# A change to a kernel

A Trainium2 kernel in raw Bass. Each change is traced through the code before it is run; then its result is given, and at the end why.

## The inputs

The reference program's inputs, by name, type and shape:

~~~text
L0_attn_X: float32 [16, 512, 128]
L0_attn_Wq: float32 [128, 128]
L0_attn_bq: float32 [128]
L0_attn_Wk: float32 [128, 128]
L0_attn_bk: float32 [128]
L0_attn_Wv: float32 [128, 128]
L0_attn_bv: float32 [128]
L0_ffn_gate_weight: float32 [8, 128]
L0_ffn_gate_bias: float32 [8]
L0_ffn_up_weights: float32 [8, 64, 128]
L0_ffn_down_weights: float32 [8, 128, 64]
L0_ffn_shared_up_weight: float32 [256, 128]
L0_ffn_shared_down_weight: float32 [128, 256]
~~~

## The kernel

This version passes the check below. Lines that stand in the diff are not repeated here, as marked.

~~~python
from contextlib import ExitStack
import concourse.bass as bass
from concourse import mybir
ALU = mybir.AluOpType
ACT = mybir.ActivationFunctionType
# ... lines 6 to 17 stand in the diff
    NB = up.shape[1]
    NX = gateT.shape[1]
    SH = NB - 4
    GROUP = NX // 2
    SCALE = float(E) ** -0.5
    S_AT = [sum(T - P * i for i in range(j)) for j in range(NT + 1)]
    with ExitStack() as ctx:
        def sb(name, shape, dt=F32):
            return ctx.enter_context(nc.sbuf_tensor(name, shape, dt))
        def pb(name, cols=512):
            return ctx.enter_context(nc.psum_tensor(name, [P, cols], F32))
        def sem(name):
            return ctx.enter_context(nc.semaphore(name))
        def row(vector):
            return vector.rearrange("(a n) -> a n", a=1)
        def column(vector):
            return vector.rearrange("(p a) -> p a", a=1)
        def tokens(tensor, k):
            return tensor[bass.ds(k, 1)].rearrange("a (t p) e -> p (a t) e", p=P)
        wq_sb, wk_sb = sb("wq_sb", [P, E]), sb("wk_sb", [P, E])
        wvr = sb("wvr", [P, E + 1])
        bq_sb, bk_sb = sb("bq_sb", [P, 1]), sb("bk_sb", [P, 1])
        bq_wide = sb("bq_wide", [P, P])
        bvr = sb("bvr", [P, E + 1])
        m_sb = sb("m_sb", [P, E])
        c_sb = sb("c_sb", [P, 1])
        gate_sb = sb("gate_sb", [P, NX])
# ... lines 45 to 54 stand in the diff
        v_sb = sb("v_sb", [P, NT, E + 1])
        vn = sb("vn", [P, NT, E])
        probsT = sb("probsT", [P, S_AT[NT]])
        neg_max, shift = sb("neg_max", [P, NT]), sb("shift", [P, NT])
# ... lines 59 to 65 stand in the diff
        mean_var = [sb(f"mean_var{i}", [P, NT, 2]) for i in range(2)]
        neg_mean = [sb(f"neg_mean{i}", [P, NT]) for i in range(2)]
        var_eps = [sb(f"var_eps{i}", [P, NT]) for i in range(2)]
        rstd = [sb(f"rstd{i}", [P, NT]) for i in range(2)]
        exp_neg = sb("exp_neg", [P, NT, NX])
        one_plus = sb("one_plus", [P, NT, NX])
        score = sb("score", [P, NT, NX])
        biased = sb("biased", [P, NT, NX])
        pair_max, pair_min = sb("pair_max", [P, 2 * NT, 2]), sb("pair_min", [P, 2 * NT, 2])
        top1, low_max, high_min = sb("top1", [P, 2 * NT]), sb("low_max", [P, 2 * NT]), sb("high_min", [P, 2 * NT])
        top2 = sb("top2", [P, 2 * NT])
        group_score = sb("group_score", [P, NT, 2])
        group_mask = sb("group_mask", [P, NT, 2])
        masked = sb("masked", [P, NT, NX])
        diff = sb("diff", [P, NT, NX, NX])
        ahead = sb("ahead", [P, NT, NX, NX])
        rank = sb("rank", [P, NT, NX])
# ... lines 83 to 93 stand in the diff
        bank_h = [pb("bank_h0"), pb("bank_h1")]
        weights_in = sem("weights_in")
# ... lines 96 to 101 stand in the diff
        s_made, max_set, shift_set = sem("s_made"), sem("max_set"), sem("shift_set")
# ... lines 103 to 117 stand in the diff
                eng.wait_ge(signal, count)
        def after_alone(eng, signal, per, k, n):
            count = k * per + n
# ... lines 121 to 127 stand in the diff
            step(1, 1, 0)
            with eng.Fori(1, SEQ // 2) as turn:
                step(turn * 2, 0, turn)
                step(turn * 2 + 1, 1, turn)
            step(SEQ, 0, SEQ // 2, attention=False)
        block = ctx.enter_context(nc.Block())
        @block.sync
        def _(sp):
            sp.dma_start(wq_sb[:], Wq).then_inc(weights_in, 16)
            sp.dma_start(wk_sb[:], Wk).then_inc(weights_in, 16)
            sp.dma_start(bq_sb[:], column(bq)).then_inc(weights_in, 16)
            sp.dma_start(bk_sb[:], column(bk)).then_inc(weights_in, 16)
            sp.dma_start(xT[0][:], XT[0]).then_inc(xT_in[0], 16)
            sp.dma_start(wvr[:, 0:E], WvT).then_inc(weights_in, 16)
            sp.dma_start(bvr[:, 0:E], row(bv).to_broadcast([P, E])).then_inc(weights_in, 16)
            sp.dma_start(x_sb[0][:], tokens(X, 0)).then_inc(x_in[0], 16)
            sp.dma_start(gate_sb[:], gateT).then_inc(weights_in, 16)
            sp.dma_start(gbias[:], row(gate_bias).to_broadcast([P, NX])).then_inc(weights_in, 16)
            sp.dma_start(up_sb[:], up).then_inc(weights_in, 16)
            sp.dma_start(down_sb[:], down).then_inc(weights_in, 16)
            sp.dma_start(xT[1][:], XT[1]).then_inc(xT_in[1], 16)
            sp.dma_start(x_sb[1][:], tokens(X, 1)).then_inc(x_in[1], 16)
            def load(k, par):
                after(sp, s_made, NT, k - 2, NT)
                sp.dma_start(xT[par][:], XT[bass.ds(k, 1)].rearrange("a p t -> (a p) t")).then_inc(xT_in[par], 16)
                after(sp, y_set, 1, k - 2, 1)
                sp.dma_start(x_sb[par][:], tokens(X, k)).then_inc(x_in[par], 16)
            def store(k, par):
                after(sp, z_set, 1, k, 1)
                sp.dma_start(tokens(out, k), z_out[par][:]).then_inc(stored[par], 16)
            with sp.Fori(1, SEQ // 2) as turn:
                load(turn * 2, 0)
                store(turn * 2 - 2, 0)
                load(turn * 2 + 1, 1)
                store(turn * 2 - 1, 1)
            store(SEQ - 2, 0)
            store(SEQ - 1, 1)
            for par in range(2):
                sp.wait_ge(stored[par], 16 * (SEQ // 2))
        @block.gpsimd
        def _(pool):
# ... lines 169 to 220 stand in the diff
            act.wait_ge(setup_made, 1)
            act.mul(m_sb[:], bank_a[:, 0:E], SCALE)
            act.mul(c_sb[:], bank_a[:, E:E + 1], SCALE)
# ... lines 224 to 229 stand in the diff
                    n = T - P * j
                    after(act, shift_set, NT, k, j + 1)
                    after(act, o_made, 1, k, 0)
                    act.activation(probsT[:, S_AT[j]:S_AT[j] + n], bank_s[j % 2][:, 0:n], ACT.Exp,
# ... lines 234 to 275 stand in the diff
                    links[0] += 1
                    instruction.then_inc(route, 1)
                    after(dve, route, ROUTE, m, links[0])
                after(dve, exp_neg_set, 1, m, 1)
                link(dve.tensor_scalar(one_plus[:], exp_neg[:], 1.0, None, ALU.add))
                link(dve.reciprocal(score[:], one_plus[:]))
                link(dve.tensor_tensor(biased[:], score[:], gbias[:].unsqueeze(1).to_broadcast([P, NT, NX]), ALU.add))
                fours = biased[:].rearrange("p t (g i) -> p (t g) i", i=GROUP)
                dve.tensor_tensor(pair_max[:], fours[:, :, 0:2], fours[:, :, 2:4], ALU.max)
                link(dve.tensor_tensor(pair_min[:], fours[:, :, 0:2], fours[:, :, 2:4], ALU.min))
                dve.tensor_tensor(top1[:], pair_max[:, :, 0], pair_max[:, :, 1], ALU.max)
                dve.tensor_tensor(low_max[:], pair_max[:, :, 0], pair_max[:, :, 1], ALU.min)
                link(dve.tensor_tensor(high_min[:], pair_min[:, :, 0], pair_min[:, :, 1], ALU.max))
                link(dve.tensor_tensor(top2[:], low_max[:], high_min[:], ALU.max))
                link(dve.tensor_tensor(group_score[:].rearrange("p t g -> p (t g)"), top1[:], top2[:], ALU.add))
                dve.tensor_tensor(group_mask[:, :, 0], group_score[:, :, 0], group_score[:, :, 1], ALU.is_ge)
                link(dve.tensor_tensor(group_mask[:, :, 1], group_score[:, :, 0], group_score[:, :, 1], ALU.is_lt))
                link(dve.tensor_tensor(masked[:].rearrange("p t (g i) -> p (t g) i", i=GROUP), fours,
                                       group_mask[:].rearrange("p t g -> p (t g)").unsqueeze(2).to_broadcast([P, 2 * NT, GROUP]),
                                       ALU.mult))
                link(dve.tensor_tensor(diff[:], masked[:].unsqueeze(2).to_broadcast([P, NT, NX, NX]),
                                       masked[:].unsqueeze(3).to_broadcast([P, NT, NX, NX]), ALU.subtract))
                link(dve.tensor_tensor(ahead[:].rearrange("p t e j -> p t (e j)"), diff[:].rearrange("p t e j -> p t (e j)"),
                                       tie[:].rearrange("p e j -> p (e j)").unsqueeze(1).to_broadcast([P, NT, NX * NX]), ALU.is_ge))
                link(dve.tensor_reduce(rank[:], ahead[:], AX.X, ALU.add))
                link(dve.scalar_tensor_tensor(out=chosen[:], in0=rank[:], scalar=2.0, in1=score[:], op0=ALU.is_lt, op1=ALU.mult))
# ... lines 302 to 316 stand in the diff
                        after(dve, rootT_kept, 1, m, 1)
                        dve.scalar_tensor_tensor(out=g_sb[b % 2][:], in0=bank_h[b % 2][:], scalar=0.0, in1=rootT[:],
                                                 op0=ALU.max, op1=ALU.mult).then_inc(g_set, 1)
                def values(n, bank):
                    after(dve, v_made, 2, k, n + 1)
                    after(dve, v_scaled, 1, k, 0)
                    dve.tensor_tensor(v_sb[:, 2 * n:2 * n + 2, :], bank[:, 0:2 * (E + 1)].rearrange("p (t e) -> p t e", t=2),
                                      bvr[:].unsqueeze(1).to_broadcast([P, 2, E + 1]), ALU.add).then_inc(v_kept, 1)
                def key_shift(j):
                    after(dve, s_made, NT, k, j + 1)
                    dve.reduce_max(neg_max[:, j:j + 1], bank_s[j % 2][:, 0:T - P * j], AX.X, negate=True).then_inc(max_set, 1)
                    after(dve, max_set, NT, k, j + 1)
                    after(dve, v_kept, 2, k, j // 2 + 1)
                    dve.tensor_scalar(shift[:, j:j + 1], neg_max[:, j:j + 1], v_sb[:, j, E:E + 1], v_sb[:, j, E:E + 1],
                                      ALU.subtract, ALU.add).then_inc(shift_set, 1)
                def token_stats(seq, src, n, bn, done):
                    for t in range(NT):
                        last = dve.bn_stats(stats[n][:, t, :], src[:, t, :])
                    last.then_inc(bn, 1)
                    after_alone(dve, bn, 1, seq, 1)
# ... lines 337 to 377 stand in the diff
            pe.wait_ge(weights_in, 16 * 10)
            pe.wait_ge(bq_spread, 1)
            pe.matmul(bank_a[:, 0:E], wk_sb[:], wq_sb[:], start=True, stop=True)
            pe.matmul(bank_a[:, E:E + 1], wq_sb[:], bk_sb[:], start=True, stop=True)
# ... lines 382 to 400 stand in the diff
                        tile = 2 * n + t
                        last = pe.matmul(bank[:, t * (E + 1):(t + 1) * (E + 1)], xT[par][:, tile * P:(tile + 1) * P], wvr[:],
                                         start=True, stop=True)
                    last.then_inc(v_made, 1)
                def scores(j):
                    n = T - P * j
                    after(pe, exp_done, NT, k, j - 1)
                    pe.matmul(bank_s[j % 2][:, 0:n], wT[:, j * P:(j + 1) * P], xT[par][:, j * P:T], start=True, stop=False,
# ... lines 409 to 449 stand in the diff
                            last = pe.matmul(bank_o[:, t * E:(t + 1) * E], probsT[:, at:at + P], vn[:, j, :],
# ... lines 451 to 477 stand in the diff
    import concourse.bacc as bacc
    from concourse.bass_utils import run_bass_kernel_spmd
    a = {name: np.asarray(value) for name, value in inputs.items()}
    X = a["L0_attn_X"]
    seq, t, e = X.shape
    routed_up, routed_down = a["L0_ffn_up_weights"], a["L0_ffn_down_weights"]
    nx, width, h = routed_up.shape
    share = P // nx
    shared_up, shared_down = a["L0_ffn_shared_up_weight"], a["L0_ffn_shared_down_weight"]
    up = np.concatenate([
        shared_up.reshape(-1, P, h).transpose(2, 0, 1),
        routed_up.reshape(nx, width // share, share, h).transpose(3, 1, 0, 2).reshape(h, width // share, P)], 1)
    down = np.concatenate([
        shared_down.reshape(h, -1, P).transpose(2, 1, 0),
        routed_down.reshape(nx, h, width // share, share).transpose(0, 3, 2, 1).reshape(P, width // share, h)], 1)
    arrays = {
        "X": X, "XT": X.transpose(0, 2, 1), "Wq": a["L0_attn_Wq"], "Wk": a["L0_attn_Wk"], "WvT": a["L0_attn_Wv"].T,
        "bq": a["L0_attn_bq"], "bk": a["L0_attn_bk"], "bv": a["L0_attn_bv"], "gateT": a["L0_ffn_gate_weight"].T,
        "gate_bias": a["L0_ffn_gate_bias"], "up": up, "down": down,
    }
    arrays = {name: np.ascontiguousarray(value) for name, value in arrays.items()}
    nc = bacc.Bacc("TRN2", target_bir_lowering=False, num_devices=1)
    args = {name: nc.dram_tensor(name, value.shape, F32, kind="ExternalInput").ap() for name, value in arrays.items()}
    args["out"] = nc.dram_tensor("out", X.shape, F32, kind="ExternalOutput").ap()
    layer_program(nc, **args)
    return run_bass_kernel_spmd(nc, [arrays], core_ids=[0]).results[0]["out"]
~~~

## The check

Each version is built for the chip and then run in the instruction-level simulator with its race detector on. The run must end, and the outputs must be finite and agree with the reference within bounds. A version can fail by a data race, a semaphore race, a deadlock, NaN or inf, wrong values, a read of memory that it has not written, or a refusal by the build. The simulator fills memory that was never written with NaN and refuses most reads of bytes that still belong to an earlier tile.

## Change 1, to the kernel above

~~~diff
--- before.py
+++ after.py
@@ -6,12 +6,19 @@
 AX = mybir.AxisListType
 F32 = mybir.dt.float32
 BF16 = mybir.dt.bfloat16
+F16 = mybir.dt.float16
+I32 = mybir.dt.int32
 P = 128
 EPS_LN = 1e-5
 EPS_TOPK = 1e-20
 ROUTED_SCALE = 2.5
 MASKED = -1e30
 SMALLEST = 1.17549435e-38
+EXPONENT_BITS = 0x7F800000
+WEIGHT_FLOOR = 1e-18
+UNIT_FLOOR = 1e-30
+RMAX = bass.bass_isa.ReduceOp.max
+HI, LO = 0, 1
 def layer_program(nc, X, XT, Wq, Wk, WvT, bq, bk, bv, gateT, gate_bias, up, down, out):
     SEQ, T, E = X.shape
     NT = T // P
@@ -45,10 +52,17 @@
         gbias = sb("gbias", [P, NX])
         up_sb = sb("up_sb", [P, NB, P])
         down_sb = sb("down_sb", [P, NB, E])
+        gate_parts = sb("gate_parts", [P, 2, NX], F16)
+        up_parts = sb("up_parts", [P, 2, NB, P], F16)
+        down_parts = sb("down_parts", [P, 2, NB, E], F16)
+        largest, largest_all = sb("largest", [P, 3]), sb("largest_all", [P, 3])
+        floor2, over2 = sb("floor2", [P, 3]), sb("over2", [P, 3])
+        neg_gate_unit, up_unit2, ffn_unit = sb("neg_gate_unit", [P, 1]), sb("up_unit2", [P, 1]), sb("ffn_unit", [P, 1])
         ident = sb("ident", [P, P])
         ident16, mask16 = sb("ident16", [P, P], BF16), sb("mask16", [P, P], BF16)
         tie = sb("tie", [P, NX, NX])
-        half, minus_half = sb("half", [P, NT * NX]), sb("minus_half", [P, NT])
+        minus_half, eps_ln = sb("minus_half", [P, NT]), sb("eps_ln", [P, NT])
+        weight_floor = sb("weight_floor", [P, 1])
         x_sb = [sb(f"x_sb{i}", [P, NT, E]) for i in range(2)]
         xT = [sb(f"xT{i}", [P, T]) for i in range(2)]
         wT = sb("wT", [P, T])
@@ -59,7 +73,7 @@
         prob_sum, prob_inv = sb("prob_sum", [P, NT]), sb("prob_inv", [P, NT])
         y_sb = sb("y_sb", [P, NT, E])
         x1 = [sb(f"x1_{i}", [P, NT, E]) for i in range(2)]
-        x1T = sb("x1T", [P, T])
+        x1T = sb("x1T", [P, 2, T], F16)
         z_sb = sb("z_sb", [P, NT, E])
         z_out = [sb(f"z_out{i}", [P, NT, E]) for i in range(2)]
         stats = [sb(f"stats{i}", [P, NT, 6]) for i in range(2)]
@@ -83,11 +97,14 @@
         chosen = sb("chosen", [P, NT, NX])
         weight_sum, weight_den, weight_inv = sb("weight_sum", [P, NT]), sb("weight_den", [P, NT]), sb("weight_inv", [P, NT])
         weight = sb("weight", [P, NT, NX])
+        log_weight, root_guess = sb("log_weight", [P, NT, NX]), sb("root_guess", [P, NT, NX])
+        guess2, newton = sb("guess2", [P, NT, NX]), sb("newton", [P, NT, NX])
+        guess_weight = sb("guess_weight", [P, NT, NX])
         root = sb("root", [P, NT, NX])
-        root_wide = sb("root_wide", [P, NT, NX, P // NX])
         rootT = sb("rootT", [P, T])
         g_sb = [sb(f"g_sb{i}", [P, T]) for i in range(2)]
-        r2 = [sb(f"r2_{i}", [P, T]) for i in range(3)]
+        r2_sb = [sb(f"r2_sb{i}", [P, T]) for i in range(2)]
+        r2 = [sb(f"r2_{i}", [P, 2, T], F16) for i in range(3)]
         bank_a, bank_b = pb("bank_a"), pb("bank_b")
         bank_s = [pb("bank_s0"), pb("bank_s1")]
         bank_o, bank_y = pb("bank_o"), pb("bank_y")
@@ -96,6 +113,7 @@
         x_in = [sem(f"x_in{i}") for i in range(2)]
         xT_in = [sem(f"xT_in{i}") for i in range(2)]
         stored = [sem(f"stored{i}") for i in range(2)]
+        parts_set, largest_set = sem("parts_set"), sem("largest_set")
         pool_const, bq_spread, setup_made, setup_kept = sem("pool_const"), sem("bq_spread"), sem("setup_made"), sem("setup_kept")
         w_made, w_kept = sem("w_made"), sem("w_kept")
         v_made, v_kept, v_scaled = sem("v_made"), sem("v_kept"), sem("v_scaled")
@@ -103,15 +121,18 @@
         exp_done, inv_set, o_made = sem("exp_done"), sem("inv_set"), sem("o_made")
         y_set, y_bn = sem("y_set"), sem("y_bn")
         y_stats, y_scale, x1_set = sem("y_stats"), sem("y_scale"), sem("x1_set")
-        x1T_made, x1T_kept = sem("x1T_made"), sem("x1T_kept")
+        x1T_made, x1T_hi, x1T_lo = sem("x1T_made"), sem("x1T_hi"), sem("x1T_lo")
         logits_made, exp_neg_set = sem("logits_made"), sem("exp_neg_set")
         route, weight_set = sem("route"), sem("weight_set")
-        root_set, root_spread = sem("root_set"), sem("root_spread")
+        log_set, guess_set, root_set = sem("log_set"), sem("guess_set"), sem("root_set")
         rootT_made, rootT_kept = sem("rootT_made"), sem("rootT_kept")
-        h_made, g_set, r2_set, down_done = sem("h_made"), sem("g_set"), sem("r2_set"), sem("down_done")
+        h_made, g_set, r2_square = sem("h_made"), sem("g_set"), sem("r2_square")
+        r2_hi, r2_lo, down_done = sem("r2_hi"), sem("r2_lo"), sem("down_done")
         z_sum, z_bn = sem("z_sum"), sem("z_bn")
         z_stats, z_scale, z_set = sem("z_stats"), sem("z_scale"), sem("z_set")
+        PARTS = 13
         ROUTE = 16
+        PRODUCTS = ((HI, HI), (LO, HI), (HI, LO))
         def after(eng, signal, per, k, n):
             count = k * per + n
             if not isinstance(count, int) or count > 0:
@@ -121,7 +142,7 @@
             if not isinstance(count, int):
                 count = eng.lower_val(count)
             if not isinstance(count, int) or count > 0:
-                eng.wait_ge(pool_const, 9)
+                eng.wait_ge(pool_const, 8)
                 eng.wait_ge(signal, count)
         def run(eng, step):
             step(0, 0, 0, experts=False)
@@ -169,52 +190,48 @@
             pool.memset(ident[:], 0.0).then_inc(pool_const, 1)
             pool.memset(mask16[:], 0.0).then_inc(pool_const, 1)
             pool.memset(tie[:], SMALLEST).then_inc(pool_const, 1)
-            pool.memset(half[:], 0.5).then_inc(pool_const, 1)
-            pool.memset(minus_half[:], -0.5).then_inc(pool_const, 1)
-            pool.wait_ge(pool_const, 5)
+            pool.memset(minus_half[:], -0.5)
+            pool.memset(eps_ln[:], EPS_LN).then_inc(pool_const, 1)
+            pool.wait_ge(pool_const, 4)
             pool.affine_select(out=ident[:], in_=ident[:], compare_op=ALU.not_equal, fill=1.0, base=0,
                                pattern=[[-1, P]], channel_multiplier=1).then_inc(pool_const, 1)
             pool.affine_select(out=mask16[:], in_=mask16[:], compare_op=ALU.is_ge, fill=MASKED, base=0,
                                pattern=[[1, P]], channel_multiplier=-1).then_inc(pool_const, 1)
             pool.affine_select(out=tie[:], in_=tie[:], compare_op=ALU.is_ge, fill=0.0, base=0,
                                pattern=[[-1, NX], [1, NX]], channel_multiplier=0).then_inc(pool_const, 1)
-            pool.wait_ge(pool_const, 8)
+            pool.wait_ge(pool_const, 7)
             pool.tensor_copy(ident16[:], ident[:]).then_inc(pool_const, 1)
-            def normalise(k, n, src, dst, scale_set, done):
-                pool.tensor_scalar(neg_mean[n][:], mean_var[n][:, :, 0], -1.0, 0.0, ALU.mult, ALU.add)
-                pool.tensor_scalar(var_eps[n][:], mean_var[n][:, :, 1], 1.0, EPS_LN, ALU.mult, ALU.add)\
-                    .then_inc(scale_set, 1)
+            pool.wait_ge(largest_set, 1)
+            pool.partition_all_reduce(largest_all[:], largest[:], P, RMAX).then_inc(largest_set, 1)
+            def token_scale(k, n, stats_set, scale_set, normalised):
+                after(pool, stats_set, 1, k, 1)
+                after(pool, normalised, 1, k, 0)
+                pool.tensor_tensor(var_eps[n][:], mean_var[n][:, :, 1], eps_ln[:], ALU.add).then_inc(scale_set, 1)
                 after(pool, scale_set, 2, k, 1)
                 pool.tensor_tensor(rstd[n][:], var_eps[n][:], minus_half[:], ALU.pow).then_inc(scale_set, 1)
-                after_alone(pool, scale_set, 2, k, 2)
-                for t in range(NT):
-                    last = pool.tensor_scalar(dst[:, t, :], src[:, t, :], neg_mean[n][:, t:t + 1],
-                                              rstd[n][:, t:t + 1], ALU.add, ALU.mult)
-                last.then_inc(done, 1)
             def step(k, par, half_k, attention=True, experts=True):
-                m, m_par = k - 1, 1 - par
-                m_half = half_k - 1 + par
-                if experts:
-                    after(pool, weight_set, 1, m, 1)
-                    after(pool, rootT_made, 1, m, 0)
-                    pool.tensor_tensor(root[:], weight[:], half[:].rearrange("p (t e) -> p t e", e=NX), ALU.pow)\
-                        .then_inc(root_set, 1)
-                    after_alone(pool, root_set, 1, m, 1)
-                    pool.tensor_copy(root_wide[:], root[:].unsqueeze(3).to_broadcast([P, NT, NX, P // NX]))\
-                        .then_inc(root_spread, 1)
+                m = k - 1
+                def low_part(b):
+                    after(pool, r2_hi, NB, m, b + 1)
+                    pool.tensor_tensor(r2[b % 3][:, LO], r2_sb[b % 2][:], r2[b % 3][:, HI], ALU.subtract).then_inc(r2_lo, 1)
+                if experts:
+                    low_part(0)
+                    low_part(1)
                 if attention:
                     after(pool, inv_set, 1, k, 1)
                     after(pool, v_kept, 2, k, 2)
                     after(pool, o_made, 1, k, 0)
                     pool.tensor_tensor(vn[:], v_sb[:, :, 0:E], prob_inv[:].unsqueeze(2).to_broadcast([P, NT, E]), ALU.mult)\
                         .then_inc(v_scaled, 1)
-                    after_alone(pool, y_stats, 1, k, 1)
-                    after_alone(pool, z_sum, 1, k - 2, 1)
-                    normalise(k, 0, y_sb, x1[par], y_scale, x1_set)
-                if experts:
-                    after_alone(pool, z_stats, 1, m, 1)
-                    after_alone(pool, stored[m_par], 16, m_half, 0)
-                    normalise(m, 1, z_sb, z_out[m_par], z_scale, z_set)
+                if experts:
+                    low_part(2)
+                if attention:
+                    token_scale(k, 0, y_stats, y_scale, x1_set)
+                if experts:
+                    low_part(3)
+                    low_part(4)
+                    low_part(5)
+                    token_scale(m, 1, z_stats, z_scale, z_set)
             run(pool, step)
         @block.scalar
         def _(act):
@@ -224,6 +241,7 @@
             act.mul(wvr[:, E:E + 1], bank_a[:, E + 1:E + 2], SCALE)
             act.mul(bvr[:, E:E + 1], bank_a[:, E + 2:E + 3], SCALE).then_inc(setup_kept, 1)
             act.wait_ge(setup_kept, 1)
+            act.wait_ge(parts_set, PARTS)
             def step(k, par, half_k, attention=True, experts=True):
                 m = k - 1
                 def exponentials(j):
@@ -234,42 +252,73 @@
                                    bias=shift[:, j:j + 1], accum_out=prob_sum[:, j:j + 1]).then_inc(exp_done, 1)
                 def square(b):
                     after(act, g_set, NB, m, b + 1)
+                    after(act, r2_lo, NB, m, b - 1)
+                    act.activation(r2_sb[b % 2][:], g_sb[b % 2][:], ACT.Square).then_inc(r2_square, 1)
+                    after(act, r2_square, NB, m, b + 1)
                     after(act, down_done, NB, m, b - 2)
-                    act.activation(r2[b % 3][:], g_sb[b % 2][:], ACT.Square).then_inc(r2_set, 1)
+                    act.copy(r2[b % 3][:, HI], r2_sb[b % 2][:]).then_inc(r2_hi, 1)
+                if attention:
+                    after(act, w_made, 1, k, 1)
+                    act.activation(wT[:], bank_a[:], ACT.Identity, bias=c_sb[:, 0:1]).then_inc(w_kept, 1)
                 if experts:
                     after(act, logits_made, 1, m, 1)
                     after(act, weight_set, 1, m, 0)
-                    act.activation(exp_neg[:], bank_a[:, 0:NT * NX].rearrange("p (t e) -> p t e", e=NX), ACT.Exp,
-                                   scale=-1.0).then_inc(exp_neg_set, 1)
-                if attention:
-                    after(act, w_made, 1, k, 1)
-                    act.activation(wT[:], bank_a[:], ACT.Identity, bias=c_sb[:, 0:1]).then_inc(w_kept, 1)
-                if experts:
+                    act.activation(exp_neg[:], bank_o[:, 0:NT * NX].rearrange("p (t e) -> p t e", e=NX), ACT.Exp,
+                                   scale=neg_gate_unit[:, 0:1]).then_inc(exp_neg_set, 1)
                     square(0)
+                if attention:
+                    exponentials(0)
+                if experts:
                     square(1)
                 if attention:
-                    exponentials(0)
                     exponentials(1)
-                if experts:
+                    exponentials(2)
+                    exponentials(3)
+                if experts:
+                    after(act, weight_set, 1, m, 1)
+                    act.activation(log_weight[:], weight[:], ACT.Ln, bias=weight_floor[:, 0:1]).then_inc(log_set, 1)
+                    after(act, log_set, 1, m, 1)
+                    after(act, root_set, 4, m, 0)
+                    act.activation(root_guess[:], log_weight[:], ACT.Exp, scale=-0.5).then_inc(guess_set, 1)
                     after(act, rootT_made, 1, m, 1)
                     after(act, g_set, NB, m, 0)
-                    act.copy(rootT[:], bank_b[:]).then_inc(rootT_kept, 1)
-                if attention:
-                    exponentials(2)
-                    exponentials(3)
-                if experts:
+                    act.copy(rootT[:], bank_a[:]).then_inc(rootT_kept, 1)
                     for b in range(2, NB):
                         square(b)
                 if attention:
                     after(act, x1T_made, 1, k, 1)
-                    act.copy(x1T[:], bank_b[:]).then_inc(x1T_kept, 1)
+                    act.copy(x1T[:, HI], bank_b[:]).then_inc(x1T_hi, 1)
             run(act, step)
         @block.vector
         def _(dve):
             dve.wait_ge(weights_in, 16 * 10)
             dve.tensor_copy(bq_wide[:], bq_sb[:, 0:1].to_broadcast([P, P])).then_inc(bq_spread, 1)
             dve.wait_ge(setup_kept, 1)
-            dve.wait_ge(pool_const, 9)
+            dve.wait_ge(pool_const, 8)
+            dve.memset(weight_floor[:], WEIGHT_FLOOR)
+            for n, w in enumerate((gate_sb, up_sb, down_sb)):
+                flat = w[:] if n == 0 else w[:].rearrange("p b c -> p (b c)")
+                last = dve.tensor_reduce(largest[:, n:n + 1], flat, AX.X, ALU.max, apply_absolute_value=True)
+            last.then_inc(largest_set, 1)
+            dve.wait_ge(largest_set, 2)
+            parts = [0]
+            def prepared(instruction):
+                parts[0] += 1
+                instruction.then_inc(parts_set, 1)
+                dve.wait_ge(parts_set, parts[0])
+            prepared(dve.tensor_scalar(largest[:], largest_all[:], UNIT_FLOOR, None, ALU.max))
+            prepared(dve.tensor_scalar(floor2[:].bitcast(I32), largest[:].bitcast(I32), EXPONENT_BITS, None, ALU.bitwise_and))
+            prepared(dve.reciprocal(over2[:], floor2[:]))
+            prepared(dve.tensor_scalar(over2[:], over2[:], 0.5, None, ALU.mult))
+            prepared(dve.tensor_scalar(neg_gate_unit[:], floor2[:, 0:1], -2.0, None, ALU.mult))
+            prepared(dve.tensor_tensor(up_unit2[:], floor2[:, 1:2], floor2[:, 1:2], ALU.mult))
+            prepared(dve.scalar_tensor_tensor(out=ffn_unit[:], in0=up_unit2[:], scalar=8.0, in1=floor2[:, 2:3],
+                                              op0=ALU.mult, op1=ALU.mult))
+            for n, (w, halves) in enumerate(((gate_sb, gate_parts), (up_sb, up_parts), (down_sb, down_parts))):
+                prepared(dve.tensor_scalar(halves[:, HI], w[:], over2[:, n:n + 1], None, ALU.mult))
+                prepared(dve.scalar_tensor_tensor(out=halves[:, LO], in0=w[:], scalar=over2[:, n:n + 1], in1=halves[:, HI],
+                                                  op0=ALU.mult, op1=ALU.subtract))
+            assert parts[0] == PARTS
             def router(m):
                 links = [0]
                 def link(instruction):
@@ -302,15 +351,25 @@
                 link(dve.tensor_reduce(weight_sum[:], chosen[:], AX.X, ALU.add))
                 link(dve.tensor_scalar(weight_den[:], weight_sum[:], EPS_TOPK, 1.0 / ROUTED_SCALE, ALU.add, ALU.mult))
                 link(dve.reciprocal(weight_inv[:], weight_den[:]))
-                after(dve, root_set, 1, m, 0)
                 dve.tensor_tensor(weight[:], chosen[:], weight_inv[:].unsqueeze(2).to_broadcast([P, NT, NX]), ALU.mult)\
                     .then_inc(weight_set, 1)
                 assert links[0] == ROUTE
+            def root_of_weight(m):
+                after(dve, guess_set, 1, m, 1)
+                dve.tensor_tensor(guess_weight[:], root_guess[:], weight[:], ALU.mult).then_inc(root_set, 1)
+                after(dve, root_set, 4, m, 1)
+                dve.tensor_tensor(guess2[:], guess_weight[:], root_guess[:], ALU.mult).then_inc(root_set, 1)
+                after(dve, root_set, 4, m, 2)
+                dve.tensor_scalar(newton[:], guess2[:], -0.5, 1.5, ALU.mult, ALU.add).then_inc(root_set, 1)
+                after(dve, root_set, 4, m, 3)
+                after(dve, rootT_made, 1, m, 0)
+                dve.tensor_tensor(root[:], newton[:], guess_weight[:], ALU.mult).then_inc(root_set, 1)
             def step(k, par, half_k, attention=True, experts=True):
                 m, m_par = k - 1, 1 - par
+                m_half = half_k - 1 + par
                 def gated(b):
                     after(dve, h_made, NB, m, b + 1)
-                    after(dve, r2_set, NB, m, b - 1)
+                    after(dve, r2_square, NB, m, b - 1)
                     if b < SH:
                         dve.tensor_scalar(g_sb[b % 2][:], bank_h[b % 2][:], 0.0, None, ALU.max).then_inc(g_set, 1)
                     else:
@@ -337,41 +396,58 @@
                     for t in range(NT):
                         last = dve.bn_aggr(mean_var[n][:, t, :], stats[n][:, t, :])
                     last.then_inc(done, 1)
+                def normalise(seq, src, n, dst, scale_set, done):
+                    after(dve, scale_set, 2, seq, 2)
+                    for t in range(NT):
+                        last = dve.tensor_scalar(dst[:, t, :], src[:, t, :], mean_var[n][:, t, 0:1], rstd[n][:, t:t + 1],
+                                                 ALU.subtract, ALU.mult)
+                    last.then_inc(done, 1)
                 if experts:
                     router(m)
                     gated(0)
+                if attention:
+                    key_shift(0)
+                if experts:
                     gated(1)
                 if attention:
-                    values(0, bank_b)
-                    key_shift(0)
+                    values(0, bank_a)
                     key_shift(1)
-                    values(1, bank_a)
+                    values(1, bank_b)
                     key_shift(2)
                     key_shift(3)
                 if experts:
+                    root_of_weight(m)
+                if attention:
+                    after(dve, exp_done, NT, k, NT)
+                    dve.reciprocal(prob_inv[:], prob_sum[:]).then_inc(inv_set, 1)
+                if experts:
                     gated(2)
                     gated(3)
                 if attention:
-                    after(dve, exp_done, NT, k, NT)
-                    dve.reciprocal(prob_inv[:], prob_sum[:]).then_inc(inv_set, 1)
-                if experts:
-                    gated(4)
-                if attention:
                     after(dve, o_made, 1, k, 1)
                     after(dve, x_in[par], 16, half_k, 16)
-                    after(dve, x1_set, 1, k, 0)
                     dve.tensor_tensor(y_sb[:].rearrange("p t e -> p (t e)"), bank_o[:],
                                       x_sb[par][:].rearrange("p t e -> p (t e)"), ALU.add).then_inc(y_set, 1)
                     after(dve, y_set, 1, k, 1)
                     token_stats(k, y_sb, 0, y_bn, y_stats)
                 if experts:
+                    gated(4)
+                if attention:
+                    normalise(k, y_sb, 0, x1[par], y_scale, x1_set)
+                if experts:
                     gated(5)
+                if attention:
+                    after(dve, x1T_hi, 1, k, 1)
+                    dve.tensor_tensor(x1T[:, LO], bank_b[:], x1T[:, HI], ALU.subtract).then_inc(x1T_lo, 1)
+                if experts:
                     after(dve, down_done, NB, m, NB)
-                    after(dve, z_set, 1, m, 0)
-                    dve.tensor_tensor(z_sb[:].rearrange("p t e -> p (t e)"), bank_y[:],
-                                      x1[m_par][:].rearrange("p t e -> p (t e)"), ALU.add).then_inc(z_sum, 1)
+                    dve.scalar_tensor_tensor(out=z_sb[:].rearrange("p t e -> p (t e)"), in0=bank_y[:], scalar=ffn_unit[:, 0:1],
+                                             in1=x1[m_par][:].rearrange("p t e -> p (t e)"), op0=ALU.mult, op1=ALU.add)\
+                        .then_inc(z_sum, 1)
                     after(dve, z_sum, 1, m, 1)
                     token_stats(m, z_sb, 1, z_bn, z_stats)
+                    after(dve, stored[m_par], 16, m_half, 0)
+                    normalise(m, z_sb, 1, z_out[m_par], z_scale, z_set)
             run(dve, step)
         @block.tensor
         def _(pe):
@@ -382,19 +458,25 @@
             pe.matmul(bank_a[:, E + 1:E + 2], wk_sb[:], bq_sb[:], start=True, stop=True)
             pe.matmul(bank_a[:, E + 2:E + 3], bq_wide[:], bk_sb[:], start=True, stop=True).then_inc(setup_made, 1)
             pe.wait_ge(setup_kept, 1)
-            pe.wait_ge(pool_const, 9)
+            pe.wait_ge(pool_const, 8)
             def step(k, par, half_k, attention=True, experts=True):
                 m = k - 1
                 def up_block(b):
-                    after(pe, x1T_kept, 1, m, 1)
+                    if b == 0:
+                        after(pe, x1T_lo, 1, m, 1)
                     after(pe, g_set, NB, m, b - 1)
-                    pe.matmul(bank_h[b % 2][:], up_sb[:, b, :], x1T[:], start=True, stop=True).then_inc(h_made, 1)
+                    for n, (w, x) in enumerate(PRODUCTS):
+                        last = pe.matmul(bank_h[b % 2][:], up_parts[:, w, b], x1T[:, x], start=(n == 0), stop=(n == 2))
+                    last.then_inc(h_made, 1)
                 def down_block(b):
-                    after(pe, r2_set, NB, m, b + 1)
-                    after(pe, z_sum, 1, m, 0)
-                    for t in range(NT):
-                        last = pe.matmul(bank_y[:, t * E:(t + 1) * E], r2[b % 3][:, t * P:(t + 1) * P], down_sb[:, b, :],
-                                         start=(b == 0 and t == 0), stop=(b == NB - 1), skip_group_check=True)
+                    after(pe, r2_lo, NB, m, b + 1)
+                    if b == 0:
+                        after(pe, z_sum, 1, m, 0)
+                    for t in range(NT):
+                        for n, (w, r) in enumerate(PRODUCTS):
+                            last = pe.matmul(bank_y[:, t * E:(t + 1) * E], r2[b % 3][:, r, t * P:(t + 1) * P],
+                                             down_parts[:, w, b], start=(b == 0 and t == 0 and n == 0),
+                                             stop=(b == NB - 1 and n == 2), skip_group_check=True)
                     last.then_inc(down_done, 1)
                 def values(n, bank):
                     for t in range(2):
@@ -409,41 +491,47 @@
                               skip_group_check=True)
                     pe.matmul(bank_s[j % 2][:, 0:P], ident16[:], mask16[:], start=False, stop=True,
                               skip_group_check=True).then_inc(s_made, 1)
+                def x1_transposed():
+                    after(pe, x1_set, 1, k, 1)
+                    after(pe, v_kept, 2, k, 2)
+                    for t in range(NT):
+                        last = pe.transpose(bank_b[:, t * P:(t + 1) * P], x1[par][:, t, :], ident[:])
+                    last.then_inc(x1T_made, 1)
                 if attention:
                     after(pe, xT_in[par], 16, half_k, 16)
-                    after(pe, exp_neg_set, 1, k, 0)
+                    after(pe, rootT_kept, 1, k - 1, 0)
                     pe.matmul(bank_a[:], m_sb[:], xT[par][:], start=True, stop=True).then_inc(w_made, 1)
                 if experts:
+                    after(pe, x1T_lo, 1, m, 1)
+                    after(pe, y_set, 1, m, 1)
+                    for t in range(NT):
+                        for n, (w, x) in enumerate(PRODUCTS):
+                            last = pe.matmul(bank_o[:, t * NX:(t + 1) * NX], x1T[:, x, t * P:(t + 1) * P], gate_parts[:, w],
+                                             start=(n == 0), stop=(n == 2))
+                    last.then_inc(logits_made, 1)
                     up_block(0)
-                    up_block(1)
-                if attention:
-                    after(pe, x1T_kept, 1, k, 0)
-                    values(0, bank_b)
+                if attention:
                     after(pe, w_kept, 1, k, 1)
                     scores(0)
+                if experts:
+                    up_block(1)
+                if attention:
+                    values(0, bank_a)
                     scores(1)
-                    values(1, bank_a)
-                if experts:
-                    after(pe, root_spread, 1, m, 1)
-                    if attention:
-                        after(pe, v_kept, 2, k, 1)
-                    else:
-                        after(pe, x1T_kept, 1, m, 1)
-                    for t in range(NT):
-                        last = pe.transpose(bank_b[:, t * P:(t + 1) * P], root_wide[:, t].rearrange("p e c -> p (e c)"), ident[:])
-                    last.then_inc(rootT_made, 1)
+                    after(pe, x1T_lo, 1, k, 0)
+                    values(1, bank_b)
+                    scores(2)
+                if experts:
                     down_block(0)
+                if attention:
+                    scores(3)
+                if experts:
                     down_block(1)
-                if attention:
-                    scores(2)
-                    scores(3)
-                if experts:
                     up_block(2)
-                    up_block(3)
                 if attention:
                     after(pe, v_scaled, 1, k, 1)
                     after(pe, exp_done, NT, k, NT)
-                    after(pe, y_set, 1, k, 0)
+                    after(pe, exp_neg_set, 1, k, 0)
                     for t in range(NT):
                         for j in range(t + 1):
                             at = S_AT[j] + (t - j) * P
@@ -451,27 +539,23 @@
                                              start=(j == 0), stop=(j == t))
                     last.then_inc(o_made, 1)
                 if experts:
+                    up_block(3)
+                    after(pe, root_set, 4, m, 4)
+                    if attention:
+                        after(pe, v_kept, 2, k, 1)
+                    for t in range(NT):
+                        last = pe.transpose(bank_a[:, t * P:(t + 1) * P],
+                                            root[:, t].unsqueeze(2).to_broadcast([P, NX, P // NX]), ident[:])
+                    last.then_inc(rootT_made, 1)
                     down_block(2)
                     up_block(4)
                     down_block(3)
                     up_block(5)
                     down_block(4)
+                if attention:
+                    x1_transposed()
+                if experts:
                     down_block(5)
-                if attention:
-                    after(pe, x1_set, 1, k, 1)
-                    if experts:
-                        after(pe, rootT_kept, 1, m, 1)
-                    else:
-                        after(pe, v_kept, 2, k, 1)
-                    for t in range(NT):
-                        last = pe.transpose(bank_b[:, t * P:(t + 1) * P], x1[par][:, t, :], ident[:])
-                    last.then_inc(x1T_made, 1)
-                    after(pe, x1T_kept, 1, k, 1)
-                    after(pe, v_kept, 2, k, 2)
-                    for t in range(NT):
-                        last = pe.matmul(bank_a[:, t * NX:(t + 1) * NX], x1T[:, t * P:(t + 1) * P], gate_sb[:],
-                                         start=True, stop=True)
-                    last.then_inc(logits_made, 1)
             run(pe, step)
 def kernel(**inputs):
     import numpy as np
~~~

### Trace

1. The hunks, in order.
- Constants: F16, I32, `EXPONENT_BITS`, `WEIGHT_FLOOR`, `UNIT_FLOOR`, `PRODUCTS`.
- Buffers: fp16 pairs `gate_parts`, `up_parts`, `down_parts`, `x1T`, `r2`; scaling columns; root temporaries; `half` and `root_wide` leave.
- Semaphores: `parts_set`, `largest_set`, `x1T_hi/lo`, `log_set`, `guess_set`, `r2_square/hi/lo`; `pool_const` total 9 becomes 8.
- Pool: one constant changed, `partition_all_reduce`, `token_scale`, `low_part`; `normalise` leaves.
- Scalar: split squares, the root guess, `exp_neg` from `bank_o`, `rootT` from `bank_a`.
- Vector: preparation of parts, `root_of_weight`, `normalise`, new order of `gated`, `key_shift`, `values`.
- Tensor: three-product matmuls, logits moved to `bank_o`, root transposes to `bank_a`, `values` banks swapped, new order.

2. Pool constants. Memsets of ident, mask16 and tie give 3. `minus_half` has no increment, and `eps_ln` gives 4, matching `wait_ge(pool_const, 4)`. Three selects give 7 and the copy gives 8. All the shown waits for 8 agree. `eps_ln` and `minus_half` precede the wait for 4 on Pool, and each core reads its own partitions.

3. Preparation on Vector. Three reductions fill `largest[:, 0:3]`, and the last gives `largest_set` 1. Pool waits for 1, reduces into `largest_all` and gives 2; Vector waits for 2 and overwrites `largest`. `prepared` is called 7 times, then 2 times for each of 3 weights: 13 = `PARTS`. Scalar waits for 13, so `neg_gate_unit` and the earlier memset of `weight_floor` are covered. PE has no wait on `parts_set`; does it read parts early? Its first reads follow `x1T_lo` at count 1, incremented by Vector after the preparation. Closed.

4. Scaling. `over2` = 1/(2f), so the logits need 2f, and `neg_gate_unit` = -2f. Squared up blocks carry 1/(4fu²) and down blocks 1/(2fd); `ffn_unit` = 8·fu²·fd. Values agree. The root for weight 0: the guess is about 1e9, times 0 gives 0, times 1.5 gives 0. It stays finite.

5. `bank_a`. In step k: w, read by Scalar (`w_kept`); `scores(0)` waits on `w_kept`, and `values(0, bank_a)` follows it on PE. The root transposes wait for `v_kept` 2k+1. The next w waits for `rootT_kept` k-1, which is the copy made in step k-1. For k=1 that count is 0, and `x1_transposed` in step 0 already waited for `v_kept` 2. Closed.

6. `bank_b` and `bank_o`. `values(1, bank_b)` waits for `x1T_lo` k, the last read of the old transpose; `x1_transposed` waits for `v_kept` 2k+2. The logits wait for `y_set` m+1, and attention output waits for `exp_neg_set` k. In `bank_y` only the first matmul sets start, so later column groups find clear bits and overwrite, as the Trainium skill's PSUM page states. Closed.

7. `r2` slots. `low_part(b)` reads `r2_sb[b % 2]`; Scalar's square waits for `r2_lo` at b-1, that is block b-2 done. The hi copy waits for `down_done` b-2, that is block b-3 done, for three slots. Closed.

8. Vector order in step 0 (`step(0, 0, 0, experts=False)`, attention True). With experts off the calls are `key_shift(0)`, `values(0, bank_a)`, `key_shift(1)`, `values(1, bank_b)`, `key_shift(2)`, `key_shift(3)`. Does `key_shift(0)` need anything `values(0)` makes? Its body, outside every hunk, reads:
`after(dve, s_made, NT, k, j + 1)`: 1, from `scores(0)`, which PE issues after w and `w_kept`; it is met.
`reduce_max(...).then_inc(max_set, 1)`, then the wait for 1: met.
`after(dve, v_kept, 2, k, j // 2 + 1)`: 2·0 + 0 + 1 = 1.
Then `tensor_scalar(shift[:, 0:1], ..., v_sb[:, 0, E:E + 1], ...)` reads what `values(0)` writes.

9. Who increments `v_kept`? Only `dve.tensor_tensor(v_sb[...]...).then_inc(v_kept, 1)` inside `values`. In the new order `values(0, bank_a)` stands after `key_shift(0)` on the same Vector stream. The wait for 1 stands at value 0, and the instruction that would raise it is behind it. `after` emits the wait, since 1 > 0. In the old order `values(0, bank_b)` stood before `key_shift(0)`, so the same wait was met.

10. Can anything else release it? PE completes `values(0, bank_a)` and raises `v_made` to 1, then `scores(1)`, then `values(1, bank_b)`, and stalls in `scores(2)` on `exp_done` 1. Scalar waits in `exponentials(0)` for `shift_set` 1. Pool waits for `inv_set` 1. Each depends on Vector. In a middle step k=5 the wait would be for 11 with the value at 10, the same cycle; the final step has no attention and does not matter.

11. Operands that could be refused at build: the transpose input `root[:, t].unsqueeze(2).to_broadcast([P, NX, P // NX])` is a three-dimensional pattern with step 0 and 128 columns in all. The access-pattern rule on the SBUF page needs only the partition in dim 0, which holds. fp16 operands with fp32 PSUM output are legal, and the transpose output is fp32 as its input. The growth in SBUF is mostly fp16 parts, a few KiB per partition. No printed line supports a refusal.

12. Forecast: the bank and slot handovers traced close, while the Vector stream waits in step 0 for its own later increment of `v_kept`. This holds on every schedule and comes before any output is stored. The run is expected to stop in a deadlock with Vector at `v_kept` ≥ 1.

Verdict before the run: it deadlocks (chance of passing: 3 in 100).

### Result

The version was refused by the build.

~~~text
AssertionError: matmul: the stationary operand (lhsT) lowers to [[32, 128], [1, 8], [0, 16]], which must be a [K, M] pattern with exactly one free dimension (got 3 dims including the partition dim); slice or rearrange lhsT so its free dims merge (the compiler back end: "RHS AP can only have one free dimension")
  line 452, in layer_program: @block.tensor
  line 559, in _: run(pe, step)
  line 149, in run: step(1, 1, 0)
  line 547, in step: last = pe.transpose(bank_a[:, t * P:(t + 1) * P],
~~~

## Trying a fix

The message prints `lhsT` as `[[32, 128], [1, 8], [0, 16]]`: 128 partitions, 8 experts at step 1, 16 copies at step 0. The two free dims cannot merge, and the stationary operand of this transpose may have only one. The added `root[:, t].unsqueeze(2).to_broadcast([P, NX, P // NX])` produced it; step 11 passed it wrongly. The repair needs 128 stored columns per tile. Vector's last root multiply can write them directly, so `root_set` keeps four increments per step; a separate copy would need another handover. Printed matmuls elsewhere use mergeable stationary slices. The refusal also hid the deadlock of steps 8 to 10: `key_shift(0)` waits for `v_kept` 2k+1 ahead of `values(0, bank_a)`, the increment's only source. It has to follow `values(0, bank_a)`.

~~~diff
--- before.py
+++ after.py
@@ -101,5 +101,5 @@
         guess2, newton = sb("guess2", [P, NT, NX]), sb("newton", [P, NT, NX])
         guess_weight = sb("guess_weight", [P, NT, NX])
-        root = sb("root", [P, NT, NX])
+        root_wide = sb("root_wide", [P, NT, NX, P // NX])
         rootT = sb("rootT", [P, T])
         g_sb = [sb(f"g_sb{i}", [P, T]) for i in range(2)]
@@ -364,5 +364,6 @@
                 after(dve, root_set, 4, m, 3)
                 after(dve, rootT_made, 1, m, 0)
-                dve.tensor_tensor(root[:], newton[:], guess_weight[:], ALU.mult).then_inc(root_set, 1)
+                dve.tensor_tensor(root_wide[:], newton[:].unsqueeze(3).to_broadcast([P, NT, NX, P // NX]),
+                                  guess_weight[:].unsqueeze(3).to_broadcast([P, NT, NX, P // NX]), ALU.mult).then_inc(root_set, 1)
             def step(k, par, half_k, attention=True, experts=True):
                 m, m_par = k - 1, 1 - par
@@ -406,10 +407,8 @@
                     router(m)
                     gated(0)
-                if attention:
+                    gated(1)
+                if attention:
+                    values(0, bank_a)
                     key_shift(0)
-                if experts:
-                    gated(1)
-                if attention:
-                    values(0, bank_a)
                     key_shift(1)
                     values(1, bank_b)
@@ -546,5 +545,5 @@
                     for t in range(NT):
                         last = pe.transpose(bank_a[:, t * P:(t + 1) * P],
-                                            root[:, t].unsqueeze(2).to_broadcast([P, NX, P // NX]), ident[:])
+                                            root_wide[:, t].rearrange("p e c -> p (e c)"), ident[:])
                     last.then_inc(rootT_made, 1)
                     down_block(2)
~~~

Each `root_wide[:, t]` merges to 128 contiguous columns, and the existing `root_set` and `rootT_made` waits guard it. `gated(1)` needs only `up_block(1)`, which PE issues before `values(0, bank_a)`, so the new Vector order opens no cycle; `v_kept` then rises before `key_shift(0)` waits. The wider buffer adds under 2 KiB per partition. The remaining risk is a hidden fault in the new preparation, the split arithmetic or a left-out line, since nothing has been simulated yet. Chance of passing: 84 in 100.

The patched version passed the check.

The pass confirms that the stored operand builds and the patched version ends correctly in the simulator; it was not run on a chip. The patch cures both faults. It gives up the unstored repeat, and `exponentials(0)` now also waits behind `gated(1)`. No run tested the reorder alone. The forecast's "`gated(1)` needs only `up_block(1)`" is false: `after(dve, r2_square, NB, m, b - 1)` also waits, for earlier steps' squares.

## Why change 1 failed

Two free dims that each have a count above 1, as here, merge only if the outer step equals inner step times inner count. Here the outer pair is `[1, 8]` and the inner pair is `[0, 16]`: the product is 0 and the outer step is 1, so they stay apart. The one-free-dim rule for a stationary operand comes from the build's message. Before the change Pool stored the repeats in `root_wide`, and `values(0, bank_b)` stood ahead of `key_shift(0)` on Vector. The second rule: an engine runs its stream in order, so a wait cannot be met by an increment that stands only behind it on that engine.

On a chip. The build refuses this version, so no program exists and nothing reaches a chip.

The trace in hindsight. Step 11 went wrong. It noted the operand's step 0 and its three dims, and let it through because "the access-pattern rule on the SBUF page needs only the partition in dim 0". It took that rule to be the only one for a stationary operand.

The diff held a strong clue, though not the rule itself. The removed line transposed `root_wide[:, t].rearrange("p e c -> p (e c)")`, a stored copy with adjacent elements. The change put a broadcast in its place.

The deadlock of steps 8 to 10 follows from the code but was not run. A refusal while building comes before any such stop, so step 12 and the verdict named a deadlock that the version never got far enough to reach. The patched version puts `values(0, bank_a)` before `key_shift(0)` on Vector and leaves the order on PE as it was. That is enough, because PE's `scores(0)` and `up_block(1)`, which stand before `values(0, bank_a)` there, wait for nothing that `key_shift(0)` makes in the same step.

To carry over. When a change gives a PE matmul (outside DoubleRow) or transpose a new stationary operand, such as a broadcast view in place of a stored copy, write out its [step, count] pairs and check that the free dims merge into one. Settle such build rules before ranking a deadlock, since the build comes before any run, and mend both.
